# A change to a kernel

A Trainium2 kernel in raw Bass. Each change is traced through the code before it is run; then its result is given, and at the end why.

## The inputs

From the reference program:

~~~python
kernel_name = 'mk_gnn_preln_d4_gnn_r64_570b59'
~~~

The reference program's inputs, by name, type and shape:

~~~text
x: float32 [100000, 64]
src: int32 [25000]
dst: int32 [25000]
edge_attr_32: float32 [25000, 32]
L0_gnn_W_msg_w: float32 [64, 160]
L0_gnn_W_msg_b: float32 [64]
L0_gnn_W_w: float32 [128, 160]
L0_gnn_W_b: float32 [128]
L0_gnn_a: float32 [128, 1]
L1_gnn_fc_w: float32 [64, 64]
L1_gnn_fc_b: float32 [64]
L2_gnn_W1: float32 [64, 64]
L2_gnn_b1: float32 [64]
L2_gnn_W2: float32 [64, 64]
L2_gnn_b2: float32 [64]
L3_gnn_W1: float32 [64, 64]
L3_gnn_b1: float32 [64]
L3_gnn_W2: float32 [64, 64]
L3_gnn_b2: float32 [64]
~~~

## The kernel

This version passes the check below. Parts that the changes do not touch are left out, as marked.

~~~python
from contextlib import ExitStack
import concourse.bass as bass
from concourse import mybir
from concourse.alu_op_type import AluOpType as ALU
F32 = mybir.dt.float32
F16 = mybir.dt.float16
I32 = mybir.dt.int32
U8 = mybir.dt.uint8
ACT = mybir.ActivationFunctionType
AX = mybir.AxisListType
P = 128
N = 100000
# ... lines 13 to 16 left out
TILES = 2 * HQ
HE = HQ * P
EPAD = TILES * P
COLS = TILES * F
ROWS = HE // 256
KP = 64 + ROWS
# ... lines 23 to 26 left out
UR = 1024
# ... lines 28 to 30 left out
HALF = LO // 2
# ... lines 32 to 34 left out
LEAD = 12
SHARED = 8
# ... lines 37 to 42 left out
def need(eng, sem, value, cap=None):
# ... lines 44 to 48 left out
    eng.wait_ge(sem, value)
def sems(nc, ctx, prefix, names):
# ... lines 51 to 53 left out
    for name, _, ring in (n.partition(":") for n in names.split()):
        if ring == "n":
            out[name] = made(name, (1, 2, 3))
        elif ring:
# ... lines 58 to 61 left out
def one(name, ctx, nc):
    sem = nc.alloc_semaphore(name)
    ctx.phase_sems.append(sem)
    return sem
class Phase:
# ... lines 67 to 72 left out
    def __exit__(self, kind, error, trace):
        if kind is None:
# ... lines 75 to 77 left out
def build(nc, A, out):
    with ExitStack() as top:
        def sb(name, shape, dt=F32, ctx=top):
            return ctx.enter_context(nc.sbuf_tensor(name, shape, dt))
        def dram(name, shape, dt=F32):
            return nc.dram_tensor(name, shape, dt).ap()
        bank = [top.enter_context(nc.psum_tensor(f"bank{i}", [P, 512], F32)) for i in range(8)]
        C = dict(
            ident=sb("ident", [P, P]), center=sb("center", [P, P]), mean=sb("mean", [P, P]),
            eps=sb("eps", [P, 1]), wconv=sb("wconv", [P, 4, P]), bias=sb("bias", [P, 4]),
            fc=sb("fc", [P, P]), brow=sb("brow", [2, P]), halves=sb("halves", [2, P]),
            src=sb("src_i", [P, TILES], I32), scat=sb("scat_i", [P, TILES], I32), addr=sb("addr_i", [P, TILES], I32),
# ... lines 90 to 92 left out
            r_open=sb("r_open", [1, KP]), r_nopen=sb("r_nopen", [1, KP]),
            same=sb("same", [P, HE], U8), keep=sb("keep", [P, COLS]))
        D = dict(
# ... lines 96 to 98 left out
            local=[dram(f"local{i}", (P, COLS)) for i in range(5)],
            rows=[dram(f"slot_rows{i}", (P, COLS)) for i in range(5)],
            res=[dram(f"res{i}", (P, COLS)) for i in range(4)], h3=dram("h3_rows", (P, COLS)))
        K = dict(nc=nc, A=A, out=out, bank=bank, C=C, D=D, sb=sb)
        with ExitStack() as early:
# ... lines 104 to 110 left out
            with ExitStack() as ctx:
                hist = index_phase(K, ctx)
                front_phase(K, hist)
            softmax_phase(K)
        main_phase(K)
# ... lines 116 to 119 left out
def index_phase(K, outer):
    nc, A, C, D, bank = K["nc"], K["A"], K["C"], K["D"], K["bank"]
    H = dict(
        io=K["sb"]("iota_f16", [P, LO], F16, outer),
        shi=K["sb"]("shi", [P, TILES], F32, outer), slo=K["sb"]("slo", [P, TILES], F32, outer),
        dhi=K["sb"]("dhi", [P, TILES], F32, outer), dlo=K["sb"]("dlo", [P, TILES], F32, outer),
        w1=K["sb"]("w1", [P, TILES], F32, outer), w2=K["sb"]("w2", [P, TILES], F32, outer),
        xin=K["sb"]("xin", [P, XRING, 2 * W], F32, outer))
# ... lines 128 to 130 left out
    with Phase(nc) as ctx:
        def sb(name, shape, dt=F32):
            return ctx.enter_context(nc.sbuf_tensor(name, shape, dt))
# ... lines 134 to 149 left out
        carry = sb("carry", [1, P])
# ... lines 151 to 159 left out
        mark = {}
        with nc.Block() as block:
# ... lines 162 to 164 left out
            def _(v):
                n = [0]
                def link(ins):
                    n[0] += 1
                    ins.then_inc(s["v"], 1)
                    v.wait_ge(s["v"], n[0])
# ... lines 171 to 187 left out
                link(v.tensor_copy(turn_rows[0:64, :], C["ident"][0:64, :]))
                link(v.tensor_tensor(C["center"][:, :], C["center"][:, :], C["ident"][:, :], ALU.add))
# ... lines 190 to 208 left out
                for i, clipped in enumerate((C["src"], C["dst"])):
# ... lines 210 to 214 left out
                same, last, nl = C["k_same"], C["k_last"], C["k_nl"]
# ... lines 216 to 218 left out
                link(v.tensor_tensor(last[:, :], ef[:, 1, :], ef[:, 3, :], ALU.not_equal))
                link(v.tensor_scalar(nl[:, :], last[:, :], -1.0, 1.0, ALU.mult, ALU.add))
                link(v.tensor_scalar(scat_k[:, :], last[:, :], -2.0 * N, 2.0 * N, ALU.mult, ALU.add))
# ... lines 222 to 230 left out
                link(v.memset(carry[:, :], 0.0))
                link(v.tensor_copy(C["r_open"][:, :], bank[0][0:1, 0:KP]))
                link(v.tensor_copy(C["r_nopen"][:, :], bank[0][0:1, 256:256 + KP]))
                link(v.tensor_tensor_scan(carry[0:1, 1:KP + 1], C["r_open"][:, :],
                                          bank[0][0:1, 128:128 + KP], 0.0, ALU.mult, ALU.add))
                mark["carry"] = n[0]
# ... lines 237 to 281 left out
            def _(g):
                g.memset(C["ident"][:, :], 0.0).then_inc(s["pool"], 1)
                g.wait_ge(s["pool"], 1)
                g.affine_select(out=C["ident"][:, :], in_=C["ident"][:, :], compare_op=ALU.not_equal, fill=1.0,
# ... lines 286 to 298 left out
            def _(sp):
                def load(dst_ap, src_ap, sem=s["weights"]):
                    sp.dma_start(dst_ap, src_ap).then_inc(sem, 16)
# ... lines 302 to 309 left out
                for i, name in enumerate(("src", "dst")):
# ... lines 311 to 358 left out
            def _(pe):
                unit = C["ident"][0:KP, 0:KP]
                def columns(i, a):
                    for j in range(2):
                        last = pe.transpose(bank[2 + i][:, 128 * j:128 * j + KP], a[0:KP, 128 * j:128 * j + P], unit)
                    return last
# ... lines 365 to 374 left out
                pe.matmul(bank[0][0:1, 0:KP], C["k_prod"][0:KP, 255:256], unit, start=True, stop=True)
                pe.matmul(bank[0][0:1, 128:128 + KP], cnt[0:KP, 255:256], unit, start=True, stop=True)
                pe.matmul(bank[0][0:1, 256:256 + KP], C["k_nprod"][0:KP, 0:1], unit, start=True, stop=True) \
                    .then_inc(s["pe"], 1)
                pe.wait_ge(s["v"], mark["carry"])
                pe.matmul(bank[1][0:KP, 0:1], carry[0:1, 0:KP], ones[0:1, 0:1],
# ... lines 381 to 387 left out
                small = C["ident"][0:F, 0:F]
# ... lines 389 to 413 left out
def fetch_node_rows(eng, A, C, H, bound, i):
# ... lines 415 to 418 left out
    index, sem = (C["dst"], H["landed"]["xd_in"][k]) if target else (C["src"], H["landed"]["xs_in"][k])
    gather_tile(eng, H["xin"][:, k, target * w + j * F:target * w + j * F + F], A["x"], bound, index[:, t:t + 1]) \
        .then_inc(sem, 16)
def front_phase(K, H):
    nc, A, C, D, bank = K["nc"], K["A"], K["C"], K["D"], K["bank"]
    n = GROUPS
    R, XR = 4, XRING
    with Phase(nc) as ctx:
        ctx.phase_sems.extend(H["held"])
        def sb(name, shape, dt=F32):
            return ctx.enter_context(nc.sbuf_tensor(f"fr_{name}", shape, dt))
# ... lines 430 to 455 left out
        def counts(g):
            first = LEAD + g * SHARED
            return range(first, min(first + SHARED // 2, TILES)), range(first + SHARED // 2, min(first + SHARED, TILES))
        last_count = -(-(TILES - LEAD) // SHARED) - 1
        with nc.Block() as block:
            @block.sync
            def _(sp):
# ... lines 463 to 484 left out
                def keep_h(g):
                    sp.wait_ge(s["hh"], g + 1)
                    sp.dma_start(of_group(D["local"][0], g), hh[:, g % 2, 0:w_of(g)]).then_inc(s["kh"][g % 2], 16)
# ... lines 488 to 534 left out
            def _(pe):
                def count(t):
                    k = t % R
                    pe.wait_ge(s["hot"], t + 1)
                    for m in range(2):
# ... lines 540 to 544 left out
                        last = pe.matmul(bank[2 + m][:, 0:HALF], d_h2[:, k, :], d_lo[:, k, part], start=False,
                                         stop=t == TILES - 1, skip_group_check=True)
                    last.then_inc(s["counted"], 1)
                def turns(g):
# ... lines 549 to 552 left out
                    for j in range(pairs_of(g)):
                        last = pe.transpose(bank[6][0:F, j * P:j * P + P], edge[:, k, j * F:j * F + F], C["ident"][:, :])
                    last.then_inc(s["e_t"], 1)
# ... lines 556 to 558 left out
                    for j in range(pairs_of(g)):
                        last = pe.transpose(bank[4][:, j * P:j * P + P], hh[:, k, j * P:j * P + P], C["ident"][:, :])
                    last.then_inc(s["h1_t"], 1)
                    if g > 0:
                        pe.wait_ge(s["hdT"], g)
                    for j in range(pairs_of(g)):
                        last = pe.transpose(bank[5][:, j * P:j * P + P], hh[:, k, w + j * P:w + j * P + P],
                                            C["ident"][:, :])
                    last.then_inc(s["hd_t"], 1)
# ... lines 568 to 595 left out
            def _(act):
                act.preload_act_table_set("natural_log_exp_and_others")
                def copies(g):
# ... lines 599 to 602 left out
                    act.activation(eT[0:EF, 0:w], bank[6][0:EF, 0:w], ACT.Copy).then_inc(s["e0T"], 1)
                    act.wait_ge(s["h1_t"], g + 1)
                    act.activation(h1T[:, 0:w], bank[4][:, 0:w], ACT.Copy).then_inc(s["h1T"], 1)
                    act.wait_ge(s["hd_t"], g + 1)
                    act.activation(hdT[:, 0:w], bank[5][:, 0:w], ACT.Copy).then_inc(s["hdT"], 1)
# ... lines 608 to 704 left out
def softmax_phase(K):
    nc, C, D, bank = K["nc"], K["C"], K["D"], K["bank"]
    with Phase(nc) as ctx:
        def sb(name, shape, dt=F32):
            return ctx.enter_context(nc.sbuf_tensor(f"sm_{name}", shape, dt))
# ... lines 710 to 712 left out
        r_gap, r_cross, unit = sb("r_gap", [1, KP]), sb("r_cross", [1, 1]), sb("unit", [1, 1])
        carry, final, back = sb("carry", [1, P]), sb("final", [1, P]), sb("back", [1, P])
# ... lines 715 to 718 left out
        mark = {}
        with nc.Block() as block:
            @block.vector
            def _(v):
                def link(ins):
                    n[0] += 1
                    ins.then_inc(s["v"], 1)
                    v.wait_ge(s["v"], n[0])
# ... lines 727 to 731 left out
                link(v.memset(unit[:, :], 1.0))
                link(v.memset(back[:, :], 0.0))
                link(v.memset(final[:, :], 0.0))
                link(v.memset(carry[:, :], 0.0))
                link(v.tensor_scalar(seam[0:KP, :], C["k_same"][0:KP, :], FAR, -FAR, ALU.mult, ALU.add))
                link(v.tensor_scalar(gap[0:KP, :], C["k_prod"][0:KP, :], FAR, -FAR, ALU.mult, ALU.add))
                link(v.tensor_scalar(r_gap[:, :], C["r_open"][:, :], FAR, -FAR, ALU.mult, ALU.add))
                link(v.tensor_scalar(r_cross[:, :], C["crossf"][0:1, :], FAR, -FAR, ALU.mult, ALU.add))
                def forward(name, out, gate, data, row_gate, gap_, op):
# ... lines 741 to 744 left out
                    link(v.tensor_tensor_scan(carry[0:1, 1:KP + 1], row_gate[:, :], bank[0][0:1, 0:KP], low,
                                              op[0], op[1]))
                    mark[name + " carry"] = n[0]
                    link(v.tensor_copy(final[:, 0:KP], carry[:, 1:KP + 1]))
                    cross = r_cross if op[0] == ALU.add else C["crossf"]
                    link(v.scalar_tensor_tensor(final[:, ROWS - 1:ROWS], carry[:, KP:KP + 1], cross[0:1, 0:1],
                                                carry[:, ROWS:ROWS + 1], op[0], op[1]))
                    link(v.scalar_tensor_tensor(back[:, KP:KP + 1], carry[:, ROWS:ROWS + 1], cross[0:1, 0:1],
                                                carry[:, KP:KP + 1], op[0], op[1]))
                    mark[name + " final"] = n[0]
# ... lines 755 to 759 left out
                def backward(name, out, data):
# ... lines 761 to 765 left out
                    link(v.tensor_tensor_scan(back[0:1, 0:KP][:, ::-1], C["r_nopen"][:, ::-1],
                                              bank[0][0:1, 0:KP][:, ::-1], back[0:1, KP:KP + 1], ALU.mult, ALU.add))
                    mark[name + " carry"] = n[0]
# ... lines 769 to 777 left out
                forward("sum", total, C["k_same"], weight, C["r_open"], C["k_prod"], (ALU.mult, ALU.add))
# ... lines 779 to 783 left out
            def _(pe):
                eye, one_ = C["ident"][0:KP, 0:KP], unit[0:1, 0:1]
                def row(name, a, at):
                    pe.wait_ge(s["v"], mark[name])
                    pe.matmul(bank[0][0:1, 0:KP], a[0:KP, at:at + 1], eye, start=True, stop=True).then_inc(s["pe"], 1)
                def column(name, a, at, to):
                    pe.wait_ge(s["v"], mark[name])
                    pe.matmul(bank[to][0:KP, 0:1], a[0:1, at:at + KP], one_, start=True, stop=True) \
                        .then_inc(s["pe"], 1)
                for up, down, a, b in (("peak", "top", peak, top), ("sum", "share", total, share)):
                    row(up, a, 255)
                    column(up + " carry", carry, 0, 1)
                    column(up + " final", final, 0, 3)
                    row(down, b, 0)
                    column(down + " carry", back, 1, 1)
# ... lines 799 to 811 left out
                for h in range(2):
                    sp.dma_start(C["same"][F * h:F * h + F, :], D["same"][h:h + 1, :].broadcast_to([F, HE])) \
                        .then_inc(s["stored"], 16)
                sp.wait_ge(s["v"], mark["att"])
                for h in range(2):
                    sp.dma_start(D["att"][h:h + 1, :].rearrange("o (c k) -> (o c) k", k=256),
                                 share[64 * h:64 * h + ROWS, :]).then_inc(s["stored"], 16)
                sp.wait_ge(s["stored"], 64)
LOCALS = GROUPS
UNITS = LOCALS + NODE_UNITS
LOCAL_ROWS = (1, 3, 2, 4)
class Nodes:
    def __init__(self, K, ctx):
        def sb(name, r, shape=W):
            return ctx.enter_context(K["nc"].sbuf_tensor(f"node_{name}", [P, r, shape], F32))
        self.x_in, self.x2, self.res, self.x3 = sb("x_in", 3), sb("x2", 2), sb("res", 2), sb("x3", 3)
        self.h1, self.cent = sb("h1", 1), sb("cent", 1)
        self.h = {2: sb("h2", 2), 3: sb("h3", 2)}
        self.act = {2: sb("act2", 1), 3: sb("act3", 1)}
        self.y, self.x4, self.rows = sb("y", 1), sb("x4", 2), sb("rows", 4)
        self.square, self.std = sb("square", 3), sb("std", 2)
        self.mean, self.var, self.lnv, self.rstd = (sb(a, 1, 8) for a in ("mean", "var", "lnv", "rstd"))
        self.s = sems(K["nc"], ctx, "node", "loaded:3 turned x2 res x3 y x4 outT out_rows stored:4 centered:n "
                      "squared:n var:n std:n rstd:n h:n conv1:n act:n conv2:n local_t:4 local_rows:4 mean1 cent1 x2_rows")
    def rows_of(self, a, u):
        first = min((u - LOCALS) * UR, N - UR)
        return a[first:first + UR, :].rearrange("(p r) f -> p r f", r=UR // P)
    def loads(self, u):
        return 16 * (u // 3 + 1)
def node_sync(K, nd, sp):
    s, n, D = nd.s, UNITS, K["D"]
    def load(u):
        need(sp, s["turned"], u - 2)
        if u < LOCALS:
            w = pairs_of(u) * P
            sp.dma_start(nd.x_in[:, u % 3, 0:w], D["lx"][:, u * W:u * W + w]).then_inc(s["loaded"][u % 3], 16)
        else:
            sp.dma_start(nd.x_in[:, u % 3, :].rearrange("p (r f) -> p r f", f=F), nd.rows_of(K["A"]["x"], u)) \
                .then_inc(s["loaded"][u % 3], 16)
    def keep_local(kind, u):
        w = pairs_of(u) * P
        sp.wait_ge(s["local_rows"][kind], u + 1)
        sp.dma_start(D["local"][LOCAL_ROWS[kind]][:, u * W:u * W + w], nd.rows[:, kind, 0:w]) \
            .then_inc(s["stored"][kind], 16)
    def write(u):
# ... lines 857 to 859 left out
            sp.wait_ge(s["stored"][(i - 1) % 4], 16 * (LOCALS + (i - 1) // 4 + 1))
        sp.dma_start(nd.rows_of(K["out"], u), nd.rows[:, i % 4, :].rearrange("p (r f) -> p r f", f=F)) \
            .then_inc(s["stored"][i % 4], 16)
    def keep(t):
        if 0 <= t - 4 < LOCALS:
            keep_local(0, t - 4)
            keep_local(2, t - 4)
        if 0 <= t - 6 < LOCALS:
            keep_local(1, t - 6)
            keep_local(3, t - 6)
    def tick(t):
        if t + 2 < n:
            load(t + 2)
        if LOCALS <= t - 7 < n:
            write(t - 7)
    return load, keep, tick
def node_tensor(K, nd, pe):
    s, n, C, bank = nd.s, UNITS, K["C"], K["bank"]
    def local(u):
        return 0 <= u < LOCALS
    def node(u):
        return LOCALS <= u < n
    def turn(src, sem):
        for j in range(GT):
            last = pe.transpose(bank[0][:, j * P:j * P + P], src[:, j * P:j * P + P], C["ident"][:, :])
        last.then_inc(sem, 1)
    def center(i, src, ready, u):
        pe.wait_ge(ready, u + 1)
        need(pe, s["h"][i], u)
        pe.matmul(bank[i][:, :], C["center"][:, :], src, start=True, stop=True).then_inc(s["centered"][i], 1)
    def variance(i, u):
        pe.wait_ge(s["squared"][i], u + 1)
        pe.matmul(bank[4][:, :], C["mean"][:, :], nd.square[:, i - 1, :], start=True, stop=True) \
            .then_inc(s["var"][i], 1)
    def conv1(i, u):
        pe.wait_ge(s["h"][i], u + 1)
        pe.matmul(bank[5 if i == 2 else 1][:, :], C["wconv"][:, 2 * i - 4, :], nd.h[i][:, u % 2, :], start=True, stop=True) \
            .then_inc(s["conv1"][i], 1)
    def conv2(i, u):
        pe.wait_ge(s["act"][i], u + 1)
        pe.matmul(bank[5 if i == 2 else 1][:, :], C["wconv"][:, 2 * i - 3, :], nd.act[i][:, 0, :], start=True, stop=True) \
            .then_inc(s["conv2"][i], 1)
    def first(t):
        if 0 <= t - 3 < n:
            need(pe, s["x3"], t - 3)
            conv1(2, t - 3)
        if 0 <= t - 2 < n:
# ... lines 907 to 909 left out
        if local(t - 3):
            if local(t - 6):
                pe.wait_ge(s["local_rows"][3], t - 5)
            elif local(t - 4):
                pe.wait_ge(s["local_rows"][2], t - 3)
            else:
                pe.wait_ge(s["x2"], t - 1)
            turn(nd.h[2][:, (t - 3) % 2, :], s["local_t"][0])
    def second(t):
        if node(t - 6):
            if t - 2 < n:
                pe.wait_ge(s["x2"], t - 1)
            else:
                pe.wait_ge(s["out_rows"], t - 6 - LOCALS)
            pe.wait_ge(s["x4"], t - 5 - LOCALS)
            turn(nd.x4[:, (t - 6) % 2, :], s["outT"])
        if 0 <= t - 5 < n:
            if node(t - 6):
                pe.wait_ge(s["y"], t - 5 - LOCALS)
            need(pe, s["act"][3], t - 5)
            conv1(3, t - 5)
        if 0 <= t - 4 < n:
            need(pe, s["std"][2], min(t - 1, n))
            need(pe, s["std"][3], t - 4)
            variance(3, t - 4)
        if local(t - 5):
            if local(t - 3):
                pe.wait_ge(s["local_rows"][0], t - 2)
            else:
                pe.wait_ge(s["local_rows"][3], t - 5)
            turn(nd.h[3][:, (t - 5) % 2, :], s["local_t"][1])
        if 0 <= t - 3 < n:
            conv2(2, t - 3)
        if 0 <= t - 1 < n:
            u = t - 1
            if node(t - 6):
                pe.wait_ge(s["out_rows"], t - 5 - LOCALS)
            elif local(t - 5):
                pe.wait_ge(s["local_rows"][1], t - 4)
            elif local(t - 3):
                pe.wait_ge(s["local_rows"][0], t - 2)
            elif local(t - 6):
                pe.wait_ge(s["local_rows"][3], t - 5)
            elif t >= 2:
                pe.wait_ge(s["x2"], t - 1)
            if local(u):
                pe.wait_ge(s["loaded"][u % 3], nd.loads(u))
            else:
                pe.wait_ge(s["x2_rows"], u - LOCALS + 1)
# ... lines 959 to 964 stand in the diff
            pe.wait_ge(s["x2"], t)
            turn(nd.act[2][:, 0, :], s["local_t"][2])
        if 0 <= t - 1 < n:
            center(2, nd.x2[:, (t - 1) % 2, :], s["x2"], t - 1)
        if local(t - 5):
            if local(t - 3):
                pe.wait_ge(s["local_rows"][2], t - 2)
            else:
# ... lines 973 to 979 stand in the diff
        return 0 <= u < LOCALS
    def log_var(i, u):
        act.wait_ge(s["var"][i], u + 1)
        need(act, s["h"][i], u)
        act.activation(nd.std[:, i - 2, :], bank[4][:, :], ACT.Ln, bias=C["eps"][:, 0:1]) \
            .then_inc(s["std"][i], 1)
    def deviation(i, u):
        act.wait_ge(s["std"][i], u + 1)
        act.activation(nd.std[:, i - 2, :], nd.std[:, i - 2, :], ACT.Exp, scale=-0.5).then_inc(s["rstd"][i], 1)
    def relu(i, u):
        act.wait_ge(s["conv1"][i], u + 1)
        if local(u - 1):
            act.wait_ge(s["local_t"][i], u)
        if u > 0 and i == 2:
            act.wait_ge(s["conv2"][2], u)
        elif u > LOCALS:
            act.wait_ge(s["conv2"][3], u - LOCALS)
        act.activation(nd.act[i][:, 0, :], bank[5 if i == 2 else 1][:, :], ACT.Relu, bias=C["bias"][:, 2 * i - 4:2 * i - 3]) \
            .then_inc(s["act"][i], 1)
    def squares(i, u):
        act.wait_ge(s["centered"][i], u + 1)
        need(act, s["var"][i], u)
        act.activation(nd.square[:, i - 1, :], bank[i][:, :], ACT.Square).then_inc(s["squared"][i], 1)
    def row_squares(u):
        act.wait_ge(s["cent1"], u - LOCALS + 1)
        act.activation(nd.square[:, 0, :], nd.cent[:, 0, :], ACT.Square).then_inc(s["squared"][1], 1)
    def row_deviation(u):
        i = u - LOCALS
        act.wait_ge(s["var"][1], i + 1)
        act.activation(nd.lnv[:, 0, :], nd.var[:, 0, :], ACT.Ln, bias=C["eps"][:, 0:1], scale=1.0 / F) \
            .then_inc(s["std"][1], 1)
        act.wait_ge(s["std"][1], i + 1)
        act.activation(nd.rstd[:, 0, :], nd.lnv[:, 0, :], ACT.Exp, scale=-0.5).then_inc(s["rstd"][1], 1)
    def local_copy(kind, u):
        act.wait_ge(s["local_t"][kind], u + 1)
        need(act, s["stored"][kind], u * 16)
        act.activation(nd.rows[:, kind, :], bank[0][:, :], ACT.Copy).then_inc(s["local_rows"][kind], 1)
    def begin(t):
        if 0 <= t - 3 < n:
            relu(2, t - 3)
        if 0 <= t - 2 < n:
            log_var(2, t - 2)
    def rest(t):
        if local(t - 3):
            local_copy(0, t - 3)
        if 0 <= t - 2 < n:
            deviation(2, t - 2)
        if LOCALS <= t - 6 < n:
            i = t - 6 - LOCALS
            act.wait_ge(s["outT"], i + 1)
            act.wait_ge(s["stored"][i % 4], 16 * (LOCALS + i // 4))
            act.activation(nd.rows[:, i % 4, :], bank[0][:, :], ACT.Copy).then_inc(s["out_rows"], 1)
        if 0 <= t - 5 < n:
            relu(3, t - 5)
        if 0 <= t - 4 < n:
            log_var(3, t - 4)
        if local(t - 5):
            local_copy(1, t - 5)
        if 0 <= t - 4 < n:
# ... lines 1039 to 1041 left out
        if 0 <= t - 1 < n:
# ... lines 1043 to 1046 left out
            act.activation(nd.x2[:, u % 2, :], bank[0][:, :], ACT.Copy).then_inc(s["x2"], 1)
# ... lines 1048 to 1051 left out
        if local(t - 3):
# ... lines 1053 to 1055 left out
        if local(t - 5):
            local_copy(3, t - 5)
    return begin, rest
def node_vector(K, nd, v):
    s, n, C, bank = nd.s, UNITS, K["C"], K["bank"]
# ... lines 1061 to 1064 left out
    def normalise(i, u):
# ... lines 1066 to 1068 left out
        if 0 <= u - 2 < LOCALS:
            v.wait_ge(s["local_t"][i - 2], u - 1)
# ... lines 1071 to 1125 left out
LATE = 20
def node_ticks(order):
    table, due, done = [], 0.0, 0
    for st, g in order:
        if g == GROUPS - 1:
            due += GAP[st]
        elif g < GROUPS - QUIET[st]:
            due += SHARE[st]
        upto = TICKS if (st, g) == ("F", GROUPS - 5) else min(int(due), TICKS)
        table.append(range(done, upto))
        done = upto
    return table
def main_phase(K):
    nc, A, C, D, bank = K["nc"], K["A"], K["C"], K["D"], K["bank"]
    R = 4
    with Phase(nc) as ctx:
        def sb(name, r, shape=W):
            return ctx.enter_context(nc.sbuf_tensor(f"mn_{name}", [P, r, shape], F32))
        nd = Nodes(K, ctx)
# ... lines 1145 to 1150 left out
        tmp = sb("tmp", 1, 2)
        pad, scales, sums = sb("pad", 2, P), sb("scales", 1, 256), sb("sums", 1, 256)
# ... lines 1153 to 1155 left out
        carry = ctx.enter_context(nc.sbuf_tensor("mn_carry", [1, P], F32))
        final = ctx.enter_context(nc.sbuf_tensor("mn_final", [1, P], F32))
        unit = ctx.enter_context(nc.sbuf_tensor("mn_unit", [1, 1], F32))
        keep = C["keep"]
        s = sems(nc, ctx, "mn", "filled:4 kv_in:2 aux_in:2 res_in:3 x_kept:3 fetched:4 gs turned total joined fcol_in:2 scaled product "
                 "mixed back part x mean cent squared var lnv rstd h row res stored h_kept:2 sent looked late late_pe so_kept")
        def w_of(g):
            return pairs_of(g) * P
        def tiles(g):
            return 2 * pairs_of(g)
        def rows3(a, g):
            return a[:, 0:w_of(g)].rearrange("p (t f) -> p t f", f=F)
        def of_group(a, g):
            return a[:, g * W:g * W + w_of(g)]
        def group3(a, g):
            return of_group(a, g).rearrange("p (t f) -> p t f", f=F)
        def wide(col, g, at=0):
            return col[:, at:at + tiles(g)].rearrange("p (t o) -> p t o", o=1).broadcast_to([P, tiles(g), F])
        def scale(col, g):
            return wide(col, g, 2 * GP * g)
        def flat(a):
            return a.rearrange("p (t f) -> (p t) f", f=F)
        n = GROUPS
        order = [(st, g) for st in STAGES for g in range(n)]
        ticks = node_ticks(order)
        late_looks = TILES - LOOK_FRONT - LOOK_SOFT
        mark = {}
        def at(st, g):
            return STAGES.index(st) * n + g
        def norm_at(st, g):
            return NORMS.index(st) * n + g
        def x_at(st, g):
            return "ABDF".index(st) * n + g
        def evicted(eng, st, g):
            if st in "CE":
                eng.wait_ge(s["row"], at(st, g) - n + 1)
            elif st == "B":
                eng.wait_ge(s["part"], g + 1)
            else:
                eng.wait_ge(s["x"], x_at(st, g) + 1)
        def turn(i, first):
            return (i - first) // R + 1
        def gathers(i):
            return 16 * sum(tiles(j % n) for j in range(n, i + 1) if j % R == i % R)
        def fcol_uses(i):
            return sum(1 for j in range(i + 1) if j % 2 == i % 2 and order[j][0] != "B")
        def h_uses(i, k):
            return sum(1 for j in range(i) if j % 2 == k and order[j][0] in "AD")
        with nc.Block() as block:
            @block.vector
            def _(v):
# ... lines 1207 to 1221 left out
                def scan(st, g):
# ... lines 1223 to 1230 left out
                    if i >= 2:
                        v.wait_ge(s["back"], i - 1)
# ... lines 1233 to 1237 left out
                    if g == n - 1:
                        v.wait_ge(s["total"], i + 1)
                        end = total[:, i % 2, w - 1:w]
                        v.tensor_scalar(tmp[0:F, 0, 0:1], end[F:P, :], C["crossf"][F:P, 0:1], None, ALU.mult) \
                            .then_inc(s["joined"], 1)
                        v.wait_ge(s["joined"], 2 * STAGES.index(st) + 1)
                        v.tensor_tensor(end[0:F, :], end[0:F, :], tmp[0:F, 0, 0:1], ALU.add).then_inc(s["joined"], 1)
# ... lines 1245 to 1258 left out
                def finish(st, g):
# ... lines 1260 to 1262 left out
                    v.wait_ge(s["back"], i + 1)
# ... lines 1264 to 1317 left out
                done, asked = [0], [0]
                def link(ins):
                    done[0] += 1
                    ins.then_inc(s["late"], 1)
                    v.wait_ge(s["late"], done[0])
# ... lines 1323 to 1325 left out
                def late():
                    v.wait_ge(s["looked"], 16 * late_looks)
                    link(v.tensor_copy(C["osc"][:, :], C["found"][:, :, 1]))
                    for half in range(2):
                        link(v.tensor_copy(pad[:, :, 64 * half:64 * half + ROWS], by_tile(C["osc"][:, :], half)))
                    mark["osc"] = done[0]
                    link(v.tensor_copy(val[:, 0, :], C["found"][:, :, 0]))
                    link(v.tensor_scalar(none[:, 0, :], val[:, 0, :], 0.0, NOWHERE, ALU.is_equal, ALU.mult))
                    link(v.tensor_copy(vi[:, :], val[:, 0, :]))
                    link(v.tensor_scalar(wi[:, :], vi[:, :], P - 1, None, ALU.bitwise_and))
                    link(v.tensor_copy(partn[:, 0, :], wi[:, :]))
                    link(v.tensor_scalar(wi[:, :], vi[:, :], 7, None, ALU.logical_shift_right))
                    link(v.tensor_copy(hi[:, 0, :], wi[:, :]))
                    link(v.scalar_tensor_tensor(partn[:, 0, :], partn[:, 0, :], float(TILES), hi[:, 0, :],
                                                ALU.mult, ALU.add))
                    link(v.scalar_tensor_tensor(C["addr"][:, :], partn[:, 0, :], -1.0, none[:, 0, :], ALU.add, ALU.add))
                    mark["addr"] = done[0]
                    answered()
                    link(v.tensor_copy(scales[0:KP, 0, :], bank[6][0:KP, 0:256]))
                    out = sums[0:KP, 0, :]
# ... lines 1346 to 1352 stand in the diff
                    link(v.scalar_tensor_tensor(final[:, ROWS - 1:ROWS], carry[:, KP:KP + 1], C["crossf"][0:1, 0:1],
# ... lines 1354 to 1360 stand in the diff
                    mark["so"] = done[0]
                head, tail = node_vector(K, nd, v)
                link(v.memset(pad[:, :, :], 0.0))
                link(v.memset(unit[:, :], 1.0))
                link(v.memset(carry[:, :], 0.0))
                link(v.memset(final[:, :], 0.0))
                for i, (st, g) in enumerate(order):
                    if g == 0:
                        gather_sum(st, g)
                    scan(st, g)
                    if g > 0:
                        finish(st, g - 1)
                    if g < n - 1:
                        gather_sum(st, g + 1)
                    if st in NORMS and g > 0:
                        variance(st, g - 1)
                    if g < n - 1:
                        for t in ticks[i][:1]:
                            head(t)
# ... lines 1380 to 1386 left out
                    for t in ticks[i]:
                        if g == n - 1 or t > ticks[i][0]:
                            head(t)
                        tail(t)
                    if i == LATE:
                        late()
            @block.sync
            def _(sp):
                def fill(st, g):
# ... lines 1396 to 1404 left out
                    if layer and g == 0:
                        kind = LOCAL_ROWS.index(layer)
                        sp.wait_ge(nd.s["stored"][kind], 16 * LOCALS)
                    sp.dma_start(ring[:, k, 0:w_of(g)], of_group(D["local"][layer], g)).then_inc(s["filled"][k], 16)
                def fill_kv(st, g):
                    i = at(st, g)
                    if st != "B":
                        if i >= 2 * n + 2:
                            sp.wait_ge(s["scaled"], i - 2 * n - 1)
                        elif i >= 2:
# ... lines 1415 to 1426 left out
                def fill_late(st, g):
# ... lines 1428 to 1430 left out
                    if st in "ABDF":
# ... lines 1432 to 1438 left out
                        if st != "A":
                            last = r - n
                            sp.wait_ge(s["x_kept"][last % 3], 16 * (last // 3 + 1))
                        sp.dma_start(rin[:, r % 3, 0:w_of(g)], of_group(D["res"]["ABDF".index(st)], g)) \
                            .then_inc(s["res_in"][r % 3], 16)
                def store(st, g):
                    i = at(st, g)
                    if st == "A":
                        sp.wait_ge(s["h"], norm_at(st, g) + 1)
                        sp.dma_start(of_group(D["rows"][0], g), h[:, i % 2, 0:w_of(g)]) \
                            .then_inc(s["h_kept"][i % 2], 16)
                    elif st != "F":
                        sp.wait_ge(s["row"], at(st, g) - n + 1)
                        sp.dma_start(of_group(D["rows"][STAGES.index(st)], g), of_group(keep, g)) \
# ... lines 1453 to 1464 left out
                load, keep_local, tick = node_sync(K, nd, sp)
# ... lines 1466 to 1470 left out
                for i, (st, g) in enumerate(order):
                    if g < n - 1:
                        for t in ticks[i]:
# ... lines 1474 to 1478 left out
                    elif st != "A" and g < n - 1:
# ... lines 1480 to 1487 left out
                    if g < n - 1:
                        for t in ticks[i]:
                            tick(t)
                    if i == LATE + 1:
                        sp.wait_ge(s["late"], mark["so"])
                        for half in range(2):
                            sp.dma_start(D["so"][half:half + 1, :].rearrange("o (c k) -> (o c) k", k=256),
                                         sums[64 * half:64 * half + ROWS, 0, :]).then_inc(s["so_kept"], 16)
                    if g == n - 1:
# ... lines 1497 to 1499 left out
                        for t in ticks[i]:
# ... lines 1501 to 1503 left out
            def _(gp):
                bound_t = limit(gp, "table_limit_m", HI * LO)
                bound, bound_o = limit(gp, "slot_limit", EPAD), limit(gp, "out_limit", N)
                def fetch(st, g):
                    i = at(st, g)
                    k = i % R
                    if st == "B" and g == 0:
                        gp.wait_ge(s["late"], mark["addr"])
                        gp.wait_ge(s["h_kept"][0], 16 * h_uses(n, 0))
                        gp.wait_ge(s["h_kept"][1], 16 * h_uses(n, 1))
                    elif g == 0:
                        gp.wait_ge(s["stored"], 16 * (i - n))
                    gp.wait_ge(s["filled"][k], 16 * turn(i, n + (k - n) % R))
                    for j in range(tiles(g)):
                        t = 2 * GP * g + j
                        gather_tile(gp, ring[:, k, j * F:j * F + F], flat(D["rows"][STAGES.index(st) - 1]), bound,
                                    C["addr"][:, t:t + 1]).then_inc(s["fetched"][k], 16)
                def send(g):
                    gp.wait_ge(s["row"], at("F", g) - n + 1)
                    for j in range(tiles(g)):
                        t = 2 * GP * g + j
                        gp.indirect_dma_start(
                            out=K["out"], out_offset=bass.IndirectOffsetOnAxis(ap=C["scat"][:, t:t + 1], axis=0),
                            in_=keep[:, t * F:t * F + F], in_offset=None,
                            bounds_check=bound_o, oob_is_err=False).then_inc(s["sent"], 16)
                for t in range(TILES - late_looks, TILES):
                    gather_tile(gp, C["found"][:, t, :], D["table"], bound_t, C["look"][:, t:t + 1]) \
                        .then_inc(s["looked"], 16)
                for st, g in order[n:]:
                    fetch(st, g)
                for k in range(4):
                    gp.wait_ge(nd.s["stored"][k], 16 * (LOCALS + (NODE_UNITS - k + 3) // 4))
                for g in range(n):
                    send(g)
                gp.wait_ge(s["sent"], 16 * TILES)
            @block.tensor
# ... lines 1540 to 1546 stand in the diff
                        pe.wait_ge(s["mixed"], i - n)
                    for j in range(pairs_of(g)):
                        c = slice(j * P, j * P + P)
                        last = pe.transpose(bank[6][:, c], ring[:, i % R, c], C["ident"][:, :])
                    last.then_inc(s["turned"], 1)
                def product(i, st, g):
                    w = w_of(g)
                    if st == "B":
                        pe.wait_ge(s["total"], i + 1)
                        if g == n - 1:
                            pe.wait_ge(s["joined"], 4)
                        pe.wait_ge(s["kv_in"][i % 2], 16 * ((i - n) // 2 + 1))
                        pe.matmul(bank[6][:, 0:w], weights[st], total[:, i % 2, 0:w], start=True, stop=False)
                        pe.matmul(bank[6][:, 0:w], C["brow"][:, :], kv[:, i % 2, 0:w], start=False, stop=True) \
                            .then_inc(s["product"], 1)
                        return
                    pe.wait_ge(s["scaled"], i - 2 * n + 1)
                    pe.matmul(bank[6][:, 0:w], weights[st], scaled[:, 0, 0:w], start=True, stop=True) \
                        .then_inc(s["product"], 1)
                def back(i, st, g):
                    if st == "A":
                        pe.wait_ge(s["total"], i + 1)
                        if g == n - 1:
                            pe.wait_ge(s["joined"], 2)
                        source = total[:, i % 2, :]
                    else:
                        pe.wait_ge(s["mixed"], i - n + 1)
                        source = mixed[:, 0, :]
                    if i >= 1:
                        evicted(pe, *order[i - 1])
                    for j in range(pairs_of(g)):
                        c = slice(j * P, j * P + P)
                        last = pe.transpose(bank[7][:, c], source[:, c], C["ident"][:, :])
                    last.then_inc(s["back"], 1)
                def late():
                    eye = C["ident"][0:KP, 0:KP]
                    pe.wait_ge(s["late"], mark["osc"])
                    for j in range(2):
# ... lines 1585 to 1594 stand in the diff
                        .then_inc(s["late_pe"], 1)
                    pe.wait_ge(s["late"], mark["so"])
# ... lines 1597 to 1603 stand in the diff
                            first(t)
                    if st != "A":
                        product(i, st, g)
                    if g == n - 1:
                        back(i, st, g)
                    for t in ticks[i]:
# ... lines 1610 to 1615 stand in the diff
            def _(act):
                act.preload_act_table_set("natural_log_exp_and_others")
                begin, rest = node_scalar(K, nd, act)
                def squares(i, g):
                    act.wait_ge(s["cent"], i + 1)
                    act.activation(square[:, 0, 0:w_of(g)], cent[:, 0, 0:w_of(g)], ACT.Square) \
                        .then_inc(s["squared"], 1)
                def deviation(i, g):
                    act.wait_ge(s["var"], i + 1)
                    act.activation(lnv[:, 0, 0:tiles(g)], var[:, 0, 0:tiles(g)], ACT.Ln, bias=C["eps"][:, 0:1],
                                   scale=1.0 / F).then_inc(s["lnv"], 1)
                    act.wait_ge(s["lnv"], i + 1)
                    act.activation(rstd[:, 0, 0:tiles(g)], lnv[:, 0, 0:tiles(g)], ACT.Exp, scale=-0.5) \
                        .then_inc(s["rstd"], 1)
                def mix(i, st, g):
                    act.wait_ge(s["product"], i - n + 1)
                    w, layer = w_of(g), "CDEF".find(st)
                    if st == "B":
                        act.activation(mixed[:, 0, 0:w], bank[6][:, 0:w], ACT.Copy).then_inc(s["mixed"], 1)
# ... lines 1635 to 1637 left out
                for i, (st, g) in enumerate(order):
                    if st in NORMS and g > 0:
                        squares(norm_at(st, g - 1), g - 1)
                    if g < n - 1:
                        for t in ticks[i][:1]:
# ... lines 1643 to 1650 left out
                    for t in ticks[i]:
                        if g == n - 1 or t > ticks[i][0]:
                            begin(t)
                        rest(t)
_INS = ["x", "src", "dst", "edge_attr_32", "L0_gnn_W_msg_w", "L0_gnn_W_msg_b", "L0_gnn_W_w", "L0_gnn_W_b",
        "L0_gnn_a", "L1_gnn_fc_w", "L1_gnn_fc_b", "L2_gnn_W1", "L2_gnn_b1", "L2_gnn_W2", "L2_gnn_b2",
        "L3_gnn_W1", "L3_gnn_b1", "L3_gnn_W2", "L3_gnn_b2"]
def kernel(**inputs):
# ... lines 1659 to 1664 left out
    for name in _INS:
        a = _np.ascontiguousarray(inputs[name])
        arrays[f"in_{name}_dram"] = a
        args[name] = nc.dram_tensor(f"in_{name}_dram", a.shape, _mybir.dt.from_np(a.dtype),
                                    kind="ExternalInput").ap()
    out = nc.dram_tensor("out_0_dram", (N, F), F32, kind="ExternalOutput").ap()
# ... lines 1671 to 1673 left out
~~~

## The check

Each version is built for the chip and then run in the instruction-level simulator with its race detector on. The run must end, and the outputs must be finite and agree with the reference within bounds. A version can fail by a data race, a semaphore race, a deadlock, NaN or inf, wrong values, a read of memory that it has not written, or a refusal by the build. The simulator fills memory that was never written with NaN and refuses most reads of bytes that still belong to an earlier tile.

## Change 1, to the kernel above

~~~diff
--- before.py
+++ after.py
@@ -959,6 +959,7 @@
             turn(nd.x_in[:, u % 3, :], s["turned"])
         if node(t - 5):
             conv2(3, t - 5)
+    def third(t):
         if 0 <= t - 3 < n:
             center(3, nd.x3[:, (t - 3) % 3, :], s["x3"], t - 3)
         if local(t - 3):
@@ -973,7 +974,7 @@
                 pe.wait_ge(s["x2"], t)
             pe.wait_ge(s["act"][3], t - 4)
             turn(nd.act[3][:, 0, :], s["local_t"][3])
-    return first, second
+    return first, second, third
 def node_scalar(K, nd, act):
     s, n, C, bank = nd.s, UNITS, K["C"], K["bank"]
     def local(u):
@@ -1346,7 +1347,7 @@
                     link(v.tensor_tensor_scan(out, C["k_same"][0:KP, :], scales[0:KP, 0, :], 0.0, ALU.mult, ALU.add))
                     mark["scan"] = done[0]
                     answered()
-                    link(v.tensor_tensor_scan(carry[0:1, 1:KP + 1], C["r_open"][:, :], bank[7][0:1, 0:KP], 0.0,
+                    link(v.tensor_tensor_scan(carry[0:1, 1:KP + 1], C["r_open"][:, :], bank[6][0:1, 256:256 + KP], 0.0,
                                               ALU.mult, ALU.add))
                     mark["carry"] = done[0]
                     link(v.tensor_copy(final[:, 0:KP], carry[:, 1:KP + 1]))
@@ -1354,7 +1355,7 @@
                                                 carry[:, ROWS:ROWS + 1], ALU.mult, ALU.add))
                     mark["final"] = done[0]
                     answered()
-                    link(v.tensor_copy(tmp[0:KP, 0, 0:1], bank[7][0:KP, 128:129]))
+                    link(v.tensor_copy(tmp[0:KP, 0, 0:1], bank[6][0:KP, 384:385]))
                     link(v.scalar_tensor_tensor(out, C["k_prod"][0:KP, :], tmp[0:KP, 0, 0:1], out, ALU.mult, ALU.add))
                     answered()
                     link(v.tensor_copy(out[:, 255:256], bank[6][0:KP, 0:1]))
@@ -1540,7 +1541,7 @@
             def _(pe):
                 weights = dict(B=C["fc"][:, :], C=C["wconv"][:, 0, :], D=C["wconv"][:, 1, :], E=C["wconv"][:, 2, :],
                                F=C["wconv"][:, 3, :])
-                first, second = node_tensor(K, nd, pe)
+                first, second, third = node_tensor(K, nd, pe)
                 def turn_rows(i, g):
                     pe.wait_ge(s["gs"], i + 1)
                     if i > n:
@@ -1585,10 +1586,10 @@
                         last = pe.transpose(bank[6][:, j * P:j * P + P], pad[:, j, :], C["ident"][:, :])
                     last.then_inc(s["late_pe"], 1)
                     pe.wait_ge(s["late"], mark["scan"])
-                    pe.matmul(bank[7][0:1, 0:KP], sums[0:KP, 0, 255:256], eye, start=True, stop=True) \
+                    pe.matmul(bank[6][0:1, 256:256 + KP], sums[0:KP, 0, 255:256], eye, start=True, stop=True) \
                         .then_inc(s["late_pe"], 1)
                     pe.wait_ge(s["late"], mark["carry"])
-                    pe.matmul(bank[7][0:KP, 128:129], carry[0:1, 0:KP], unit[0:1, 0:1], start=True, stop=True) \
+                    pe.matmul(bank[6][0:KP, 384:385], carry[0:1, 0:KP], unit[0:1, 0:1], start=True, stop=True) \
                         .then_inc(s["late_pe"], 1)
                     pe.wait_ge(s["late"], mark["final"])
                     pe.matmul(bank[6][0:KP, 0:1], final[0:1, 0:KP], unit[0:1, 0:1], start=True, stop=True) \
@@ -1597,7 +1598,7 @@
                 for i, (st, g) in enumerate(order):
                     if st != "A":
                         turn_rows(i, g)
-                    if g > 0:
+                    if st != "A" and g > 0:
                         back(i - 1, st, g - 1)
                     if g < n - 1:
                         for t in ticks[i][:1]:
@@ -1610,6 +1611,11 @@
                         if g == n - 1 or t > ticks[i][0]:
                             first(t)
                         second(t)
+                        if st == "A" and g < n - 1 and t == ticks[i][0]:
+                            back(i, st, g)
+                        third(t)
+                    if st == "A" and g < n - 1 and not ticks[i]:
+                        back(i, st, g)
                     if i == LATE:
                         late()
             @block.scalar
~~~

### Trace

**Step 1. The diff, hunk by hunk.**
- Hunk 1: `node_tensor` is split. `second` now ends after `conv2(3, t - 5)`. A new `third(t)` begins with `center(3, ...)` and keeps the remaining local turns and `center(2, ...)`.
- Hunk 2: it returns `first, second, third`.
- Hunk 3: vector `late()` scans from `bank[6][0:1, 256:256 + KP]` instead of `bank[7][0:1, 0:KP]`.
- Hunk 4: vector `late()` copies `tmp` from `bank[6][0:KP, 384:385]` instead of `bank[7][0:KP, 128:129]`.
- Hunk 5: the tensor block unpacks three functions.
- Hunk 6: two tensor matmuls in `late()` move to the same new bank 6 columns.
- Hunk 7: the `back(i - 1, st, g - 1)` at the loop head is now skipped in stage A.
- Hunk 8: stage A issues `back(i, st, g)` between `second(t)` and `third(t)` of the first tick, or after the tick loop when there are no ticks.

**Step 2. Node split.** The tensor order inside a tick is still first, second, third, with the same bodies and waits. Only stage A puts something between `second` and `third`, and that is a `back` into bank 7. The printed node code uses banks 0 to 5. `pe` is the only engine given `third`, and it is unpacked at its one printed use. `third` uses `local`, `center`, `turn`, `n`, `s` and `nd`, all from the enclosing scope. The value `u` from `u = t - 1` is set in `second`; the printed part of `third` does not read it. Nothing is lost here.

**Step 3. Is each stage A group backed exactly once?** Before: iterations i = 1 to n-1 issued `back(i - 1)`, and g == n-1 also issued `back(n - 1)`.
- Now, for i = 0 with ticks, one `back(0)` comes when `t == ticks[0][0]`; with an empty range, `not ticks[i]` gives it.
- A middle i = 10 gives `back(10)` in the same way.
- i = n-2 gives `back(n - 2)`. i = n-1 gives only `back(n - 1)` through `if g == n - 1`.
- At i = n (B, g = 0) nothing is issued at the head. At i = n+1, `back(n, "B", 0)` comes as before.

The count of `s["back"]` is n after stage A, as before.

**Step 4. Can the earlier `back` form a cycle?** `back(i)` waits `s["total"] >= i + 1` and, for i ≥ 1, `evicted`, which is `s["x"] >= i`.
- The vector stream at iteration i runs `scan(st, g)`, then `finish(st, g - 1)`, and only then the node heads and tails.
- `scan(i)` waits `back >= i - 1`, so iteration 10 needs `back(8)`, issued two iterations earlier.
- `finish` for group i-1 waits `back >= i`, that is `back(i - 1)`, now issued in iteration i-1.

So the vector work that `back(i)` depends on needs tensor work from earlier iterations. For i = 0 only `scan(0)` is needed. The line that writes `s["x"]` is left out; the `finish` wait is the printed tie. `third(t)` now sits behind `back(i)`, but vector reaches `scan(i)` and `finish(i-1)` before this iteration's heads and tails. No cycle appears in the printed lines.

**Step 5. Are `total` and bank 7 safe?** `total[:, i % 2, :]` is rewritten by scan i+2, which waits `back >= i + 1`. The result of `back(20)` stays in bank 7 over `late()`, because `finish` of group 20 reads it in iteration 21. The old `late` would have overwritten it with its bank 7 matmuls. That explains hunks 3, 4 and 6: no printed `late` line touches bank 7 after the change.

**Step 6. Is bank 6 otherwise free during `late()`?** `gp` waits `mark["addr"]` before the first B fetch, so LATE = 20 must lie before B's first result is needed, in stage A. `turn_rows` and `product` are the main-loop writers of bank 6 and run only for `st != "A"`. Columns: KP ≤ 128, since the code slices 128-partition tiles with KP, so 256 to 256+KP ends at or before 384, and 384 is one further column. All fit in 512 fp32. The row matmul is a single start/stop group, and `start=True` clears the bank's bits, not its data.

**Step 7. The tensor/vector handshake, with counts.** `late_pe` becomes 1 after the pad transposes, 2 after the row at 256, 3 after the column at 384, and 4 after `bank[6][0:KP, 0:1]`. The body of `answered()` is left out; its calls and the `asked` counter match waits for 1, 2, 3 and 4.
- Matmul 2 waits `mark["scan"]`, which follows the linked copy of `bank[6][0:KP, 0:256]`. That read has finished.
- Matmul 3 waits `mark["carry"]`, which follows the linked scan of `bank[6][0:1, 256:...]`. That read has finished too. Vector's next two instructions read and write only `final`, `carry` and `crossf`, in SBUF.
- Matmul 4 waits only `s["late"] >= mark["final"]`, then writes `bank[6][0:KP, 0:1]`.

**Step 8. What does vector do after `mark["final"]`?** Its next lines are `answered()` (the third) and then `link(v.tensor_copy(tmp[0:KP, 0, 0:1], bank[6][0:KP, 384:385]))`. The third answer is matmul 3, whose increment depends only on `mark["carry"]`, so it may already have arrived. Once `late` reaches `mark["final"]`, both engines may go: tensor writes bank 6 column 0 on partitions 0 to KP-1, and vector reads bank 6 column 384 on the same partitions.

Does anything make matmul 4 wait for that copy? Its only wait is `mark["final"]`, taken before the copy's link. Does anything make the copy wait for matmul 4? That would need `late_pe >= 4`, which is the next `answered()`, after the copy and the `scalar_tensor_tensor`. Neither order exists.

**Step 9. Do disjoint columns excuse it?** The Trainium skill's PSUM page says that a TensorE write and a VectorE read in one bank and quadrant at the same time collide, whatever the addresses, and that the guard must be by bank × quadrant. Before the change the read was in bank 7 and the write in bank 6, so this pair needed no order. `softmax_phase` likewise sends the "carry" column to bank 1 and the "final" column to bank 3.

**Step 10. The tail of `late()`.** The final `tensor_copy(out[:, 255:256], bank[6][0:KP, 0:1])` follows the fourth answer, and tensor then waits `mark["so"]`. B's later use of bank 6 is behind that wait. Closed.

**Step 11. Weighing.** The moved `back` calls look consistent, with complete counts and no cycle. The surviving fault is in `late()`: matmul 4 and the copy of column 384 share bank 6 and are both released by `mark["final"]`. The two start within a short time of each other on any schedule. The forecast is a PSUM bank conflict between tensor and vector, reported as a data race.

Verdict before the run: it fails with a data race (chance of passing: 9 in 100).

### Result

The version failed with a data race.

~~~text
PsumBankConflict: PSUM bank conflict (core 0): DVE READ(bank6) and the earlier PE WRITE(bank6) both use PSUM bank 6, partitions 0-31, and nothing orders them: the earlier instruction is PE instruction #2222 and engine DVE is only synchronized with PE instructions through #2221.
Prior Instruction I-16230 :  PE Matmult wait:S[mn_late]>=21 out=[dt.float32@bank6_set:[[512, 113], [1, 1]]] in=[dt.float32@mn_unit_set:[[1, 1], [1, 1]], dt.float32@mn_final_set:[[128, 1], [1, 113]]] start_tensor_calc=True stop_tensor_calc=True tile_size=(32, 128) tile_position=(0, 0)  update:S[mn_late_pe]++1
Current Instruction I-6251 : DVE TensorCopy wait:S[mn_late_pe]>=3 out=[dt.float32@mn_tmp_set:[[2, 113], [1, 1]]] in=[dt.float32@bank6_set+384:[[512, 113], [1, 1]]]  update:S[mn_late]++1
~~~

## Trying a fix

Step 8 found it. `mn_late>=21` on the PE Matmult is `mark["final"]`; DVE's `mn_late_pe>=3` reaches only #2221, the column-384 matmul, leaving #2222 unordered. The column-0 matmul must wait for the `tmp` copy, which makes `late` 22.

~~~diff
--- before.py
+++ after.py
@@ -1357,4 +1357,5 @@
                     answered()
                     link(v.tensor_copy(tmp[0:KP, 0, 0:1], bank[6][0:KP, 384:385]))
+                    mark["tmp"] = done[0]
                     link(v.scalar_tensor_tensor(out, C["k_prod"][0:KP, :], tmp[0:KP, 0, 0:1], out, ALU.mult, ALU.add))
                     answered()
@@ -1592,5 +1593,5 @@
                     pe.matmul(bank[6][0:KP, 384:385], carry[0:1, 0:KP], unit[0:1, 0:1], start=True, stop=True) \
                         .then_inc(s["late_pe"], 1)
-                    pe.wait_ge(s["late"], mark["final"])
+                    pe.wait_ge(s["late"], mark["tmp"])
                     pe.matmul(bank[6][0:KP, 0:1], final[0:1, 0:KP], unit[0:1, 0:1], start=True, stop=True) \
                         .then_inc(s["late_pe"], 1)
~~~

The copy finishes before the fourth matmul starts, and count 22 also covers `final` at 21. No cycle arises: the copy needs only the third answer, whose matmul waits `mark["carry"]`. The increment counts stay the same, and the last read of bank 6 follows the fourth answer. The remaining risk is a second fault around the moved `back`, whose readers of bank 7 are partly left out; it looks small. Chance of passing: 90 in 100.

The patched version passed the check.

The pass confirms that ordering this pair closes the race, and no second fault showed; the patched version was not run on a chip. It cures the fault, and gives up the overlap of the fourth matmul with the copy and with the third answer before it. "must wait for the `tmp` copy" is too strong: the opposite order, the copy waiting for the fourth answer, would also separate the pair.

## Why change 1 failed

The deciding rule is the Trainium skill's PSUM page: a TensorE write and a VectorE read in one bank and quadrant at once collide even at disjoint columns. The page reports status 1004, and that colliding readers mostly get wrong data, less of it for smaller footprints. A chip would be open to that harm whenever the two overlap (not run). Change 1 moved the read from bank 7 into bank 6, where the write lies, and added no order between the two.

The trace in hindsight. Step 8 decided it, and step 9 supplied the bank rule. The message's `mn_late_pe>=3` settles what step 7 left open about the left-out body of `answered()` for this pair. Step 6's placing of `LATE = 20` "in stage A" is inferred, since `GROUPS` is not printed. Step 11's "within a short time of each other on any schedule" is a guess about timing. The checker needs only the missing order. Step 4 leaned on the left-out line that writes `s["x"]`; the patched version ran to its end, so the moved `back` calls did not deadlock in that run.

To carry over. When a PSUM operand is moved into a bank that another engine also reads or writes, list every access of that bank and check that semaphores, directly or through a chain of waits, order each pair from two engines that shares a quadrant, even where the columns are disjoint.
